# Tensor engine: a set of semaphore waits kept only in the unrolled first and last steps of the software pipeline, dropped from its hardware loop

A Trainium2 kernel in raw Bass, reviewed for correctness before it was run.

## The reference

~~~python
import numpy as np
import jax
import jax.numpy as jnp
def _softmax(x, axis=-1):
    return jax.nn.softmax(x, axis=axis)
def _gelu(x):
    return jax.nn.gelu(x, approximate=True)
def _silu(x):
    return jax.nn.silu(x)
def _sigmoid(x):
    return jax.nn.sigmoid(x)
def _layernorm(x, axis=-1, eps=1e-05):
    m = jnp.mean(x, axis=axis, keepdims=True)
    v = jnp.var(x, axis=axis, keepdims=True)
    return (x - m) / jnp.sqrt(v + eps)
def _scatter_add(tgt, idx, src, axis=0):
    return tgt.at[idx].add(src)
def _segment_sum(src, seg, n):
    return jax.ops.segment_sum(src, seg, n)
kernel_name = 'mk_lm_tower_d1_tok_ids256_r4_a9478b'
def setup_inputs(seed: int=0):
    np.random.seed(seed)
    _w = jnp.asarray
    def _rec_inputs():
        import jax
        import jax.numpy as jnp
        _rk = jax.random.key(seed)
        x = jax.random.randint(jax.random.fold_in(_rk, 1), (128, 128), 0, 100001, jnp.int32)
        return x
    x = _rec_inputs()
    def _L0_tok_setup():
        import jax, jax.numpy as jnp
        import numpy as np
        NUM_ITEMS = 25000
        D = 64
        FOURIER_DIM = 64
        VISIT_DIM = 24
        RESIDUAL_SCALE = 0.1
        LN_EPS = 1e-05
        def _layer_norm(x, gamma, beta):
            mu = jnp.mean(x, axis=-1, keepdims=True)
            var = jnp.mean(jnp.square(x - mu), axis=-1, keepdims=True)
            return (x - mu) * jax.lax.rsqrt(var + LN_EPS) * gamma + beta
        key = jax.random.key(seed)
        ks = jax.random.split(key, 12)
        item_ids = jax.random.randint(ks[0], (128, 512), 0, NUM_ITEMS + 1)
        emb_table = 0.02 * jax.random.normal(ks[1], (NUM_ITEMS + 1, D), dtype=jnp.float32)
        emb_table = emb_table.at[0].set(0.0)
        geo_table = jax.random.normal(ks[2], (NUM_ITEMS + 1, FOURIER_DIM), dtype=jnp.float32)
        visit_table = jax.random.uniform(ks[3], (NUM_ITEMS + 1, VISIT_DIM), dtype=jnp.float32)
        def xavier(k, fan_in, fan_out):
            lim = np.sqrt(6.0 / (fan_in + fan_out))
            return jax.random.uniform(k, (fan_in, fan_out), jnp.float32, -lim, lim)
        w_item = xavier(ks[4], D, D)
        b_item = jnp.zeros((D,), jnp.float32)
        w_geo = xavier(ks[5], FOURIER_DIM, D)
        b_geo = jnp.zeros((D,), jnp.float32)
        w_visit = xavier(ks[6], VISIT_DIM, D)
        b_visit = jnp.zeros((D,), jnp.float32)
        w_fuse = xavier(ks[7], 3 * D, D)
        b_fuse = jnp.zeros((D,), jnp.float32)
        ln_gamma = jnp.ones((D,), jnp.float32)
        ln_beta = jnp.zeros((D,), jnp.float32)
        return dict(item_ids=item_ids, emb_table=emb_table, geo_table=geo_table, visit_table=visit_table, w_item=w_item, b_item=b_item, w_geo=w_geo, b_geo=b_geo, w_visit=w_visit, b_visit=b_visit, w_fuse=w_fuse, b_fuse=b_fuse, ln_gamma=ln_gamma, ln_beta=ln_beta)
    _L0_tok_all = _L0_tok_setup()
    _L0_tok_in = {k: v for k, v in _L0_tok_all.items() if k in ('emb_table', 'geo_table', 'visit_table', 'w_item', 'b_item', 'w_geo', 'b_geo', 'w_visit', 'b_visit', 'w_fuse', 'b_fuse', 'ln_gamma', 'ln_beta')}
    del _L0_tok_all
    def _L0_attn_setup():
        import jax, jax.numpy as jnp
        import numpy as np
        DIM = 64
        HEADS = 4
        HEAD_DIM = DIM // HEADS
        SCALE = HEAD_DIM ** (-0.5)
        key = jax.random.key(seed)
        ks = jax.random.split(key, 9)
        B, N, C = (2, 1024, DIM)
        x = jax.random.normal(ks[0], (B, N, C), dtype=jnp.float32)
        lim = np.sqrt(6.0 / (C + C)).astype(np.float32)
        def w(k):
            return jax.random.uniform(k, (C, C), dtype=jnp.float32, minval=-lim, maxval=lim)
        return {'x': x, 'Wq': w(ks[1]), 'bq': jnp.zeros((C,), jnp.float32), 'Wk': w(ks[2]), 'bk': jnp.zeros((C,), jnp.float32), 'Wv': w(ks[3]), 'bv': jnp.zeros((C,), jnp.float32), 'Wo': w(ks[4]), 'bo': jnp.zeros((C,), jnp.float32)}
    _L0_attn_all = _L0_attn_setup()
    _L0_attn_in = {k: v for k, v in _L0_attn_all.items() if k in ('Wq', 'bq', 'Wk', 'bk', 'Wv', 'bv', 'Wo', 'bo')}
    del _L0_attn_all
    def _L0_ffn_setup():
        import jax, jax.numpy as jnp
        import numpy as np
        B, S, D = (8, 1024, 64)
        H = 4 * D
        CAPACITY = 0.5
        key = jax.random.key(seed)
        ks = jax.random.split(key, 6)
        x = jax.random.normal(ks[0], (B, S, D), dtype=jnp.float32)
        attention_mask = jnp.zeros((B, 1, 1, S), dtype=jnp.float32)
        wr = jax.random.normal(ks[1], (D, 1), dtype=jnp.float32) * 0.02
        br = jnp.zeros((1,), dtype=jnp.float32)
        w1 = jax.random.normal(ks[2], (D, H), dtype=jnp.float32) * 0.02
        b1 = jnp.zeros((H,), dtype=jnp.float32)
        w2 = jax.random.normal(ks[3], (H, D), dtype=jnp.float32) * 0.02
        b2 = jnp.zeros((D,), dtype=jnp.float32)
        return {'x': x, 'attention_mask': attention_mask, 'wr': wr, 'br': br, 'w1': w1, 'b1': b1, 'w2': w2, 'b2': b2}
    _L0_ffn_all = _L0_ffn_setup()
    _L0_ffn_in = {k: v for k, v in _L0_ffn_all.items() if k in ('attention_mask', 'wr', 'br', 'w1', 'b1', 'w2', 'b2')}
    del _L0_ffn_all
    return {'x': x, 'L0_tok_emb_table': _L0_tok_in['emb_table'], 'L0_tok_geo_table': _L0_tok_in['geo_table'], 'L0_tok_visit_table': _L0_tok_in['visit_table'], 'L0_tok_w_item': _L0_tok_in['w_item'], 'L0_tok_b_item': _L0_tok_in['b_item'], 'L0_tok_w_geo': _L0_tok_in['w_geo'], 'L0_tok_b_geo': _L0_tok_in['b_geo'], 'L0_tok_w_visit': _L0_tok_in['w_visit'], 'L0_tok_b_visit': _L0_tok_in['b_visit'], 'L0_tok_w_fuse': _L0_tok_in['w_fuse'], 'L0_tok_b_fuse': _L0_tok_in['b_fuse'], 'L0_tok_ln_gamma': _L0_tok_in['ln_gamma'], 'L0_tok_ln_beta': _L0_tok_in['ln_beta'], 'L0_attn_Wq': _L0_attn_in['Wq'], 'L0_attn_bq': _L0_attn_in['bq'], 'L0_attn_Wk': _L0_attn_in['Wk'], 'L0_attn_bk': _L0_attn_in['bk'], 'L0_attn_Wv': _L0_attn_in['Wv'], 'L0_attn_bv': _L0_attn_in['bv'], 'L0_attn_Wo': _L0_attn_in['Wo'], 'L0_attn_bo': _L0_attn_in['bo'], 'L0_ffn_attention_mask': _L0_ffn_in['attention_mask'], 'L0_ffn_wr': _L0_ffn_in['wr'], 'L0_ffn_br': _L0_ffn_in['br'], 'L0_ffn_w1': _L0_ffn_in['w1'], 'L0_ffn_b1': _L0_ffn_in['b1'], 'L0_ffn_w2': _L0_ffn_in['w2'], 'L0_ffn_b2': _L0_ffn_in['b2']}
def reference(x, L0_tok_emb_table, L0_tok_geo_table, L0_tok_visit_table, L0_tok_w_item, L0_tok_b_item, L0_tok_w_geo, L0_tok_b_geo, L0_tok_w_visit, L0_tok_b_visit, L0_tok_w_fuse, L0_tok_b_fuse, L0_tok_ln_gamma, L0_tok_ln_beta, L0_attn_Wq, L0_attn_bq, L0_attn_Wk, L0_attn_bk, L0_attn_Wv, L0_attn_bv, L0_attn_Wo, L0_attn_bo, L0_ffn_attention_mask, L0_ffn_wr, L0_ffn_br, L0_ffn_w1, L0_ffn_b1, L0_ffn_w2, L0_ffn_b2):
    import jax
    import jax.numpy as jnp
    def _L0_tok_ref(item_ids, emb_table, geo_table, visit_table, w_item, b_item, w_geo, b_geo, w_visit, b_visit, w_fuse, b_fuse, ln_gamma, ln_beta):
        import jax, jax.numpy as jnp
        import numpy as np
        NUM_ITEMS = 25000
        D = 64
        FOURIER_DIM = 64
        VISIT_DIM = 24
        RESIDUAL_SCALE = 0.1
        LN_EPS = 1e-05
        def _layer_norm(x, gamma, beta):
            mu = jnp.mean(x, axis=-1, keepdims=True)
            var = jnp.mean(jnp.square(x - mu), axis=-1, keepdims=True)
            return (x - mu) * jax.lax.rsqrt(var + LN_EPS) * gamma + beta
        gelu = lambda x: jax.nn.gelu(x, approximate=False)
        safe_ids = jnp.clip(item_ids, 0, emb_table.shape[0] - 1)
        item_emb = emb_table[safe_ids]
        fourier_feat = geo_table[safe_ids]
        visit_feat = visit_table[safe_ids]
        item_h = gelu(item_emb @ w_item + b_item)
        geo_h = gelu(fourier_feat @ w_geo + b_geo)
        visit_h = gelu(visit_feat @ w_visit + b_visit)
        cat = jnp.concatenate([item_h, geo_h, visit_h], axis=-1)
        fused = _layer_norm(gelu(cat @ w_fuse + b_fuse), ln_gamma, ln_beta)
        valid_mask = (item_ids != 0)[..., None].astype(fused.dtype)
        fused = fused * valid_mask
        return item_emb + RESIDUAL_SCALE * fused
    def _L0_attn_ref(x, Wq, bq, Wk, bk, Wv, bv, Wo, bo):
        import jax, jax.numpy as jnp
        import numpy as np
        DIM = 64
        HEADS = 4
        HEAD_DIM = DIM // HEADS
        SCALE = HEAD_DIM ** (-0.5)
        B, N, C = x.shape
        x = jnp.clip(x, -10000.0, 10000.0)
        def heads(t):
            return t.reshape(B, N, HEADS, HEAD_DIM).transpose(0, 2, 1, 3)
        q = heads((x @ Wq.T + bq).astype(jnp.float32))
        k = heads((x @ Wk.T + bk).astype(jnp.float32))
        v = heads((x @ Wv.T + bv).astype(jnp.float32))
        attn = jnp.einsum('bhnd,bhmd->bhnm', q, k) * SCALE
        attn = jax.nn.softmax(attn, axis=-1)
        out = jnp.einsum('bhnm,bhmd->bhnd', attn, v)
        out = out.transpose(0, 2, 1, 3).reshape(B, N, C)
        out = out.astype(jnp.bfloat16).astype(jnp.float32)
        return out @ Wo.T + bo
    def _L0_ffn_ref(x, attention_mask, wr, br, w1, b1, w2, b2):
        import jax, jax.numpy as jnp
        import numpy as np
        B, S, D = (8, 1024, 64)
        H = 4 * D
        CAPACITY = 0.5
        b, s, d = x.shape
        weights = (jnp.einsum('bsd,do->bso', x, wr) + br)[..., 0]
        k = max(1, int(CAPACITY * s))
        kk = k - 1 if k > 1 else 1
        _, idx = jax.lax.top_k(weights, k)
        sel_idx = idx[:, :kk]
        sel = jnp.take_along_axis(x, sel_idx[:, :, None], axis=1)
        h = jax.nn.gelu(jnp.einsum('bkd,dh->bkh', sel, w1) + b1)
        y = jnp.einsum('bkh,hd->bkd', h, w2) + b2
        w_sel = jnp.take_along_axis(weights, sel_idx, axis=1)
        y = y * w_sel[..., None]
        batch_idx = jnp.arange(b)[:, None]
        processed = jnp.zeros_like(x).at[batch_idx, sel_idx].set(y)
        return processed + x
    h = _L0_tok_ref(x, L0_tok_emb_table, L0_tok_geo_table, L0_tok_visit_table, L0_tok_w_item, L0_tok_b_item, L0_tok_w_geo, L0_tok_b_geo, L0_tok_w_visit, L0_tok_b_visit, L0_tok_w_fuse, L0_tok_b_fuse, L0_tok_ln_gamma, L0_tok_ln_beta)
    h = h + _L0_attn_ref(_layernorm(h, axis=-1), L0_attn_Wq, L0_attn_bq, L0_attn_Wk, L0_attn_bk, L0_attn_Wv, L0_attn_bv, L0_attn_Wo, L0_attn_bo)
    h = h + _L0_ffn_ref(_layernorm(h, axis=-1), L0_ffn_attention_mask, L0_ffn_wr, L0_ffn_br, L0_ffn_w1, L0_ffn_b1, L0_ffn_w2, L0_ffn_b2)
    return h
_drawn_inputs = setup_inputs
def setup_inputs(seed=0):
    import zlib
    import numpy as np
    out = dict(_drawn_inputs(seed))
    spreads = {'L0_tok_b_item': (0.0, 0.1),
     'L0_tok_b_geo': (0.0, 0.1),
     'L0_tok_b_visit': (0.0, 0.1),
     'L0_tok_b_fuse': (0.0, 0.1),
     'L0_tok_ln_gamma': (1.0, 0.2),
     'L0_tok_ln_beta': (0.0, 0.1),
     'L0_attn_bq': (0.0, 0.652),
     'L0_attn_bk': (0.0, 0.8),
     'L0_attn_bv': (0.0, 0.1),
     'L0_attn_bo': (0.0, 0.1),
     'L0_ffn_b1': (0.0, 0.8),
     'L0_ffn_b2': (0.0, 0.8)}
    factors = {'L0_tok_w_item': 2.709, 'L0_ffn_wr': 8.0, 'L0_ffn_w1': 8.0, 'L0_ffn_w2': 8.0}
    for name, (base, spread) in spreads.items():
        noise = np.random.default_rng([zlib.crc32(name.encode()), seed]).standard_normal(out[name].shape)
        drawn = base * np.exp(spread * noise) if base else spread * noise
        out[name] = jnp.asarray(drawn.astype(out[name].dtype))
    for name, factor in factors.items():
        out[name] = (out[name] * factor).astype(out[name].dtype)
    return out
~~~

## The kernel before

This version passed the check below.

Parts that the change does not touch are left out, as marked.

~~~python
from contextlib import ExitStack
import concourse.bass as bass
from concourse import mybir
F32 = mybir.dt.float32
F32R = mybir.dt.float32r
BF16 = mybir.dt.bfloat16
I32 = mybir.dt.int32
ALU = mybir.AluOpType
ACT = mybir.ActivationFunctionType
AX = mybir.AxisListType.X
P = 128
D = 64
VD = 24
FEAT = 2 * D + VD
HEADS = 4
HD = D // HEADS
HID = 4 * D
GB = 4
NG = P // GB
GT = GB * P
KEEP = P // 2 - 1
LN_EPS = 1e-5
SCALE = HD ** -0.5
LOWEST = -3.0e38
FIRST = 4
TAIL = P - GB * 4
PARTS = ((0, TAIL), (TAIL, P))
DVE_SUMS = ((0, 16), (16, 8), (24, 16), (40, 8), (48, 8), (56, 8), (TAIL, 8), (P - GB, GB))
POOL_SUMS = ((64, 8), (72, 8), (80, 8), (88, 8), (96, 8), (104, 8), (TAIL + 8, 4))
ACT_SCALES = (2, 5)
STORES = "DPDDPDDPPPDPDPD"
SPLIT_ROUNDS = 4
_COLS = [
# ... lines 34 to 43 left out
PACKED = _at
SPLIT = COL["w_1"][1]
def build(nc, ids, table, packed, out):
    with ExitStack() as ctx:
        def sb(name, shape, dt=F32):
            return ctx.enter_context(nc.sbuf_tensor(name, shape, dt))
        def sem(name):
            return ctx.enter_context(nc.semaphore(name))
# ... lines 52 to 69 left out
        R = sb("R", [P, P, D])
        Y = sb("Y", [P, P, D])
        W = sb("W", [P, P])
        idx = [sb(f"idx{p}", [P, GB], I32) for p in range(2)]
        G = [sb(f"G{p}", [P, GB, FEAT]) for p in range(2)]
# ... lines 75 to 97 left out
        V = [sb(f"V{p}", [P, GB, HEADS, HD + 1]) for p in range(2)]
# ... lines 99 to 111 left out
        left = sb("left", [P, P])
        top = sb("top", [P, 8])
        over = sb("over", [P, P])
        equal = sb("equal", [P, P])
        order = sb("order", [P, P])
        room = sb("room", [P, 1])
        coef_t = sb("coef_t", [P, P])
        coef = sb("coef", [P, P])
        bank = [ctx.enter_context(nc.psum_tensor(f"bank{n}", [P, 512], F32)) for n in range(8)]
        ids_in = sem("ids_in")
        consts_in = sem("consts_in")
        consts_ready = sem("consts_ready")
        zeros_ready = sem("zeros_ready")
        bd_zeros_ready = sem("bd_zeros_ready")
        ids_ready = sem("ids_ready")
        gathered = [sem(f"gathered{p}") for p in range(2)]
        k_pair_in = [sem(f"k_pair_in{p}") for p in range(2)]
        q_bd_in = [sem(f"q_bd_in{p}") for p in range(2)]
        S = {n: sem(n) for n in (
            "idx_ready", "gv_ready", "gt_ready", "vt_ready", "gt_out", "vt_out", "ig_ready", "vi_ready",
            "cat_ready", "catv_ready", "fu_ready", "fused_ready", "ft_ready",
            "st1_ready", "mv1_ready", "rs1_ready", "rm1_ready", "t1_ready",
            "u0_ready", "u_ready", "h1_ready", "st2_ready", "mv2_ready", "rs2_ready", "x2_ready",
            "x2h_ready", "x2s_ready", "xt_ready", "x2t_ready", "q_ready", "k_ready", "v_ready",
            "qm_ready", "qs_ready", "kh_ready", "kl_ready", "v_lo_ready", "v_out", "k_bd_in",
            "s_ready", "max_ready", "mt_ready", "max_t_ready", "max_row_in", "st_ready",
            "prob_ready", "pv_ready", "rsum_ready", "o_ready", "ot_ready", "o_t_ready", "wo_ready",
            "h2_ready", "st3_ready", "mv3_ready", "rs3_ready", "x3_ready", "x3h_ready",
            "x3s_ready", "xw_ready", "w_ready", "r_ready", "x3t_ready", "x3t_out", "f1_ready",
            "hid_ready", "f2_ready", "y_ready",
        )}
        wT_ready, topk_step, coefT_ready, cT_ready, coef_ready = (
            sem(n) for n in ("wT_ready", "topk_step", "coefT_ready", "cT_ready", "coef_ready"))
        scaled, summed, pool_scaled, pool_summed = (
            sem(n) for n in ("scaled", "summed", "pool_scaled", "pool_summed"))
        act_scaled = sem("act_scaled")
        stored = sem("stored")
        passed = sem("passed")
        def wait(eng, name, per, g, k=None, alone=False):
            k = per if k is None else k
            if type(g) is int:
                if g < 0:
                    return
                if g >= NG:
                    g, k = NG - 1, per
            eng.wait_ge(S[name], g * per + k)
            if alone and type(g) is not int:
                eng.sem_inc(passed, 1)
        def on(g):
            return type(g) is not int or 0 <= g < NG
        def of(tile, g):
            return tile[:, bass.ds(g * GB, GB)]
        def pipeline(eng, step, ahead=2):
            turns = (NG - ahead - FIRST) // 2
            for i in range(-2, FIRST):
                step(i, i % 2, i // 2)
            with eng.Fori(0, turns) as t:
                for odd in range(2):
                    step(t * 2 + (FIRST + odd), odd, t + FIRST // 2)
            for i in range(FIRST + 2 * turns, NG + 2):
                step(i, i % 2, i // 2)
        def late(i):
            return type(i) is int and i >= NG
        def ffn_bank(d, n):
            return bank[2 - n] if late(d + 1) else bank[7 - n]
        def wo_bank(e):
            return bank[3] if late(e + 1) else bank[6]
        block = ctx.enter_context(nc.Block())
        @block.sync
        def _(sp):
            sp.dma_start(ids_sb[:, :], ids).then_inc(ids_in, 16)
            sp.dma_start(wt[:, :], packed).then_inc(consts_in, 16)
            sp.wait_ge(zeros_ready, 4)
            sp.wait_ge(bd_zeros_ready, 1)
            def step(i, odd, half):
                b, c = i + 1, i
                if on(c):
                    wait(sp, "max_t_ready", 1, c)
                    wait(sp, "st_ready", GB, c - 1)
                    sp.dma_start(max_row[0:1, :, :].rearrange("p b (h q) -> p (b h) q", h=HEADS
                                                              ).bitcast(F32),
                                 max_t[:, :].bitcast(F32)).then_inc(S["max_row_in"], 16)
                if on(b):
                    wait(sp, "kh_ready", 1, b)
                    wait(sp, "s_ready", GB, b - 1)
                    for h in range(HEADS):
                        rows = slice(32 * h, 32 * h + 32)
                        sp.dma_start(k_bd[rows, :, h, :].bitcast(F32),
                                     k_hi[1 - odd][rows, :].rearrange("p (b k) -> p b k", b=GB
                                                                      ).bitcast(F32)
                                     ).then_inc(S["k_bd_in"], 16)
                    wait(sp, "st_ready", GB, b - 2)
                    for pair in range(2):
                        rows = slice(64 * pair, 64 * pair + 64)
                        sp.dma_start(k_pair[1 - odd][0:64, pair, :].bitcast(F32),
                                     k_hi[1 - odd][rows, :].bitcast(F32)
                                     ).then_inc(k_pair_in[1 - odd], 16)
                    wait(sp, "qs_ready", 1, b)
                    for h in range(HEADS):
                        rows = slice(32 * h, 32 * h + 32)
# ... lines 212 to 239 left out
        def _(pool):
            def fetch(g, par):
                pool.tensor_copy(idx[par][:, :], of(idx_all, g)).then_inc(S["idx_ready"], 1)
                wait(pool, "idx_ready", 1, g, alone=True)
                wait(pool, "gt_ready", 1, g - 2, alone=True)
                wait(pool, "gv_ready", 1, g - 2, alone=True)
                wait(pool, "u_ready", 1, g - 2, alone=True)
                for b in range(GB):
                    pool.indirect_dma_start(
                        G[par][:, b, :], None, table,
                        bass.IndirectOffsetOnAxis(ap=idx[par][:, b:b + 1], axis=0),
                    ).then_inc(gathered[par], 16)
            def rstd(mv, rs, src, dst, g):
                wait(pool, src, 1, g, alone=True)
                pool.tensor_scalar(rs[:, :], mv[:, :, 1], LN_EPS, None, ALU.add
                                   ).then_inc(S[dst], 1)
                wait(pool, dst, 2, g, 1, alone=True)
                pool.tensor_tensor(rs[:, :], rs[:, :], minus_half[:, :], ALU.pow
                                   ).then_inc(S[dst], 1)
            def visit(g, par, g_half):
                pool.wait_ge(gathered[par], g_half * 64 + 64)
                wait(pool, "vt_ready", 1, g - 1, alone=True)
                pool.tensor_copy(gv[:, :, :], G[par][:, :, 2 * D:FEAT]).then_inc(S["gv_ready"], 1)
            pool.wait_ge(ids_ready, 2)
# ... lines 264 to 284 left out
            def step(i, odd, half):
# ... lines 286 to 290 left out
                if on(d):
                    wait(pool, "x3_ready", 1, d, alone=True)
                    wait(pool, "w_ready", 1, d - 1, alone=True)
                    pool.tensor_tensor(xw[:, :, :], x3[:, :, :],
                                       w["wr"].unsqueeze(1).to_broadcast([P, GB, D]), ALU.mult
# ... lines 296 to 298 left out
                if on(a):
                    wait(pool, "h1_ready", 1, a - 1, alone=True)
                    pool.tensor_tensor(
                        u0[:, :, :], of(valid, a).unsqueeze(2).to_broadcast([P, GB, D]),
                        b_tenth[:, :].unsqueeze(1).to_broadcast([P, GB, D]), ALU.mult
                    ).then_inc(S["u0_ready"], 1)
                    wait(pool, "u0_ready", 1, a, alone=True)
                    pool.tensor_tensor(u[:, :, :], u0[:, :, :], G[odd][:, :, 0:D], ALU.add
                                       ).then_inc(S["u_ready"], 1)
                if on(nxt):
                    visit(nxt, 1 - odd, half + 1 + odd)
                if on(a):
                    rstd(mv1, rs1, "mv1_ready", "rs1_ready", a)
                    wait(pool, "rs1_ready", 2, a, alone=True)
                    pool.tensor_tensor(rs1[:, :], rs1[:, :], of(valid, a), ALU.mult
                                       ).then_inc(S["rm1_ready"], 1)
                if on(a):
                    rstd(mv2, rs2, "mv2_ready", "rs2_ready", a)
                if type(i) is int and i >= NG - 1:
                    pool.wait_ge(coef_ready, 1)
                    wait(pool, "y_ready", 1, TAIL // GB - 1)
                    for n in {NG - 1: (0,), NG: (1,), NG + 1: (2, 3, 4, 5)}[i]:
                        add_routed(n)
            pipeline(pool, step, ahead=3)
            pool.wait_ge(coef_ready, 2)
            wait(pool, "y_ready", 1, NG - 2)
            add_routed(len(POOL_SUMS) - 1)
        @block.scalar
        def _(act):
            def scale_routed(n):
                act.wait_ge(coef_ready, 1)
                wait(act, "y_ready", 1, TAIL // GB - 1)
                first, count = DVE_SUMS[n]
                for q in range(first, first + count):
# ... lines 333 to 341 left out
            def step(i, odd, half):
                a, b, c, e, d = i + 2, i + 1, i, i - 1, i - 2
                if on(a):
                    wait(act, "gt_ready", 1, a)
                    act.activation(ig_in[:, :], bank[4][:, :], ACT.Copy).then_inc(S["gt_out"], 1)
                    wait(act, "vt_ready", 1, a)
                    act.activation(vi_in[0:GB * VD, :], bank[5][0:GB * VD, 0:P], ACT.Copy
                                   ).then_inc(S["vt_out"], 1)
                    wait(act, "ig_ready", 1, a)
                    act.activation(cat[:, :], bank[6][:, :], ACT.Gelu, bias=w["b_ig"]
                                   ).then_inc(S["cat_ready"], 1)
                    wait(act, "vi_ready", 1, a)
                    act.activation(catv[:, :], bank[7][:, 0:2 * P], ACT.Gelu, bias=w["b_vi"]
                                   ).then_inc(S["catv_ready"], 1)
                if on(a):
                    wait(act, "fu_ready", 1, a)
                    wait(act, "ft_ready", 1, a - 1)
                    act.activation(fused[:, :], bank[6][:, 0:2 * P], ACT.Gelu, bias=w["b_fu"]
                                   ).then_inc(S["fused_ready"], 1)
                if on(b):
                    wait(act, "xt_ready", 1, b)
# ... lines 363 to 369 left out
                if on(b):
                    wait(act, "q_ready", 1, b)
                    wait(act, "qs_ready", 1, b - 1)
                    act.activation(q_mask[:, :].bitcast(F32R), bank[4][:, :], ACT.Identity,
                                   bias=bq_lo[:, :], scale=w["lo_row"]).then_inc(S["qm_ready"], 1)
# ... lines 375 to 389 left out
                if on(d):
                    wait(act, "f2_ready", 1, d - 1)
                    for m in range(2):
                        wait(act, "f1_ready", 2, d, m + 1)
                        act.activation(hid[:, m, :], ffn_bank(d, m)[:, :], ACT.Gelu_apprx_tanh,
                                       bias=w["b_1"][:, m:m + 1]).then_inc(S["hid_ready"], 1)
                for s in range(GB):
                    if on(c):
                        wait(act, "pv_ready", 1, c - 1)
                        wait(act, "st_ready", GB, c, s + 1)
                        act.activation(prob[:, s, :, :].rearrange("p h q -> p (h q)"),
                                       bank[s][:, :], ACT.Exp, scale=SCALE
                                       ).then_inc(S["prob_ready"], 1)
                    if s == 0 and on(e) and not late(i):
                        attention_out(e)
            pipeline(act, step)
        @block.vector
        def _(dve):
            dve.wait_ge(ids_in, 16)
            dve.tensor_scalar(idx_all[:, :], ids_sb[:, :], 0, 25000, ALU.max, ALU.min
                              ).then_inc(ids_ready, 1)
            dve.tensor_scalar(valid[:, :], ids_sb[:, :], 0, None, ALU.not_equal
                              ).then_inc(ids_ready, 1)
            dve.memset(ones_r[:, :].bitcast(F32), 1.0)
# ... lines 414 to 417 left out
            dve.tensor_copy(ident_bf[:, :], ident)
            dve.tensor_scalar(g_tenth[:, :], w["gamma"], 0.1, None, ALU.mult)
            dve.tensor_scalar(b_tenth[:, :], w["beta"], 0.1, None, ALU.mult)
            dve.tensor_tensor(bq_lo[:, :], w["b_q"], w["lo_row"], ALU.mult).then_inc(topk_step, 1)
            dve.wait_ge(topk_step, 1)
# ... lines 423 to 445 left out
            def moments(st, mv, st_done, mv_done, g):
                wait(dve, st_done, 1, g, alone=True)
                for b in range(GB):
                    last = dve.bn_aggr(mv[:, b, :], st[:, b, :])
# ... lines 450 to 469 left out
            def take_weights(part):
                rows = slice(0, PARTS[part][1] - PARTS[part][0])
                dve.wait_ge(wT_ready, part + 1)
                done(dve.tensor_scalar(wt_rank[rows, :], bank[4 * (1 - part)][rows, 0:P],
                                       w["br"][rows, :], None, ALU.add))
            def rounds(part, r0, r1):
                rows = slice(0, PARTS[part][1] - PARTS[part][0])
# ... lines 477 to 480 left out
            def select(part):
                rows = slice(0, PARTS[part][1] - PARTS[part][0])
                done(dve.max(top[rows, :], left[rows, :]))
                least = top[rows, KEEP % 8 - 1:KEEP % 8]
                dve.tensor_scalar(over[rows, :], wt_rank[rows, :], least, None, ALU.is_gt)
                done(dve.tensor_scalar(equal[rows, :], wt_rank[rows, :], least, None,
                                       ALU.is_equal))
                dve.tensor_reduce(room[rows, :], over[rows, :], AX, ALU.add, negate=True)
                done(dve.tensor_tensor_scan(order[rows, :], ones_r[rows, :].bitcast(F32),
                                            equal[rows, :], 0.0, ALU.mult, ALU.add))
                done(dve.tensor_scalar(room[rows, :], room[rows, :], float(KEEP), None, ALU.add))
                done(dve.scalar_tensor_tensor(order[rows, :], order[rows, :], room[rows, :],
                                              equal[rows, :], ALU.is_le, ALU.mult))
# ... lines 494 to 514 left out
            def ffn_out(d):
                wait(dve, "f2_ready", 1, d)
                dve.tensor_tensor(
                    of(Y, d), ffn_bank(d, 0)[:, 0:GB * D].rearrange("p (b d) -> p b d", b=GB),
                    w["b2"].unsqueeze(1).to_broadcast([P, GB, D]), ALU.add
                ).then_inc(S["y_ready"], 1)
            def maxima(c, seqs):
                for s in seqs:
                    wait(dve, "s_ready", GB, c, s + 1)
                    dve.tensor_reduce(neg_max[:, HEADS * s:HEADS * s + HEADS],
                                      bank[s][:, :].rearrange("p (h k) -> p h k", h=HEADS),
                                      AX, ALU.max, negate=True).then_inc(S["max_ready"], 1)
            def step(i, odd, half):
                a, b, c, e, d = i + 2, i + 1, i, i - 1, i - 2
# ... lines 529 to 535 left out
                if on(d):
                    wait(dve, "h2_ready", 1, d, alone=True)
                    stats(kept(d), st3, "st3_ready", d)
                if on(c):
# ... lines 540 to 542 left out
                if on(c):
                    maxima(c, (1,))
                if type(i) is int and i == NG - 2:
                    take_weights(0)
                if on(b):
# ... lines 548 to 565 left out
                if on(e):
# ... lines 567 to 572 left out
                    dve.tensor_tensor(
                        o[:, :, 0:D].rearrange("p b (h d) -> p b h d", h=HEADS), pv[:, :, :, 0:HD],
                        rsum[:, :, :].unsqueeze(3).to_broadcast([P, GB, HEADS, HD]), ALU.mult
                    ).then_inc(S["o_ready"], 1)
                if on(b):
                    wait(dve, "qm_ready", 1, b)
# ... lines 579 to 581 left out
                    dve.scalar_tensor_tensor(q_s[:, :], bank[4][:, :], w["b_q"], q_mask[:, :],
                                             ALU.add, ALU.subtract).then_inc(S["qs_ready"], 1)
                if on(a):
                    wait(dve, "ft_ready", 1, a, alone=True)
                    stats(lambda s: ft[:, s, :], st1, "st1_ready", a)
                if on(b):
# ... lines 588 to 593 left out
                if on(a):
                    moments(st1, mv1, "st1_ready", "mv1_ready", a)
                    wait(dve, "mv1_ready", 1, a)
                    for s in range(GB):
                        last = dve.scalar_tensor_tensor(t1[:, s, :], ft[:, s, :], mv1[:, s, 0:1],
                                                        g_tenth[:, :], ALU.subtract, ALU.mult)
                    last.then_inc(S["t1_ready"], 1)
                if on(b):
                    wait(dve, "v_ready", 1, b)
# ... lines 603 to 612 left out
                                      ).then_inc(S["w_ready"], 1)
                if on(b):
                    wait(dve, "v_lo_ready", 1, b)
                    dve.tensor_tensor(v_new, v_new, v_ps[:, :, 0], ALU.add
                                      ).then_inc(S["v_out"], 1)
                if on(a):
                    wait(dve, "t1_ready", 1, a)
                    wait(dve, "u_ready", 1, a)
                    wait(dve, "rm1_ready", 1, a)
                    for s in range(GB):
                        last = dve.scalar_tensor_tensor(kept(a)(s), t1[:, s, :], rs1[:, s:s + 1],
                                                        u[:, s, :], ALU.mult, ALU.add)
                    last.then_inc(S["h1_ready"], 1)
                if on(a):
                    wait(dve, "h1_ready", 1, a, alone=True)
                    stats(kept(a), st2, "st2_ready", a)
                if type(i) is int and i == NG - 2:
                    rounds(0, 0, SPLIT_ROUNDS)
                if type(i) is int and i == NG - 1:
                    rounds(0, SPLIT_ROUNDS, KEEP // 8)
                    select(0)
                if type(i) is int and i == NG - 1:
                    take_coef(0)
                    wait(dve, "r_ready", 1, TAIL // GB - 1)
                    add_routed(0)
                if on(d) and not late(i):
                    ffn_out(d)
                if type(i) is int and i == NG:
                    add_routed(2)
                    add_routed(3)
            pipeline(dve, step)
            take_weights(1)
            rounds(1, 0, KEEP // 8)
            select(1)
            ffn_out(NG - 2)
            add_routed(5)
            take_coef(1)
            wait(dve, "r_ready", 1, NG - 1)
            add_routed(6)
            ffn_out(NG - 1)
            wait(dve, "y_ready", 1, NG - 1)
            add_routed(7)
        @block.tensor
        def _(pe):
            pe.wait_ge(consts_ready, 1)
            pe.wait_ge(zeros_ready, 3)
            mm = nc.tensor.matmul
            def attention_t(e):
                wait(pe, "o_ready", 1, e)
                wait(pe, "t1_ready", 1, e + 3)
                for s in range(GB):
                    last = mm(bank[5][:, s * P // 2:(s + 1) * P // 2].bitcast(BF16),
                              o[:, s, :], ident_bf[:, :], start=True, stop=True,
                              is_transpose=True)
                last.then_inc(S["ot_ready"], 1)
            def project(e):
                wait(pe, "o_t_ready", 1, e)
                if late(e + 1):
                    wait(pe, "prob_ready", GB, e)
                else:
                    wait(pe, "hid_ready", 2, e - 1)
                for s in range(GB):
                    for n in range(3):
                        last = mm(wo_bank(e)[:, s * D:(s + 1) * D],
                                  o_t[0:D + 1, s * P:(s + 1) * P], wo_part[0:D + 1, n, :],
                                  start=(n == 0), stop=(n == 2))
                last.then_inc(S["wo_ready"], 1)
            def ffn_second(d):
                wait(pe, "hid_ready", 2, d)
                for s in range(GB):
                    for m in range(2):
                        last = mm(ffn_bank(d, 0)[:, s * D:(s + 1) * D],
                                  hid[:, m, s * P:(s + 1) * P], w["w_2"][:, m * D:(m + 1) * D], start=(m == 0), stop=(m == 1))
                last.then_inc(S["f2_ready"], 1)
            def weights_t(part):
                first, end = PARTS[part]
                wait(pe, "w_ready", 1, end // GB - 1)
                wait(pe, "v_out", 1, NG - 2 + part)
                mm(bank[4 * (1 - part)][0:end - first, 0:P], W[:, first:end], ident,
                   start=True, stop=True, is_transpose=True).then_inc(wT_ready, 1)
            def coefficients(part):
                rows = slice(0, PARTS[part][1] - PARTS[part][0])
                pe.wait_ge(coefT_ready, part + 1)
                mm(bank[4][:, rows], coef_t[rows, :], ident[rows, rows],
                   start=True, stop=True, is_transpose=True).then_inc(cT_ready, 1)
            def values(e, odd, seqs):
                for s in seqs:
                    for h in range(HEADS):
                        at = (s * HEADS + h) * (HD + 1)
                        last = mm(bank[5][:, at:at + HD + 1], prob[:, s, h, :],
                                  V[1 - odd][:, s, h, :], start=True, stop=True)
                return last
            def scores_t(c, odd, seqs):
                for s in seqs:
                    tok = slice(s * P, (s + 1) * P)
                    mm(bank[s][:, :], ones_r[:, :], max_row[:, s, :], start=True, stop=False)
                    for pair in range(2):
                        last = mm(bank[s][:, pair * 2 * P:(pair + 1) * 2 * P],
                                  k_pair[odd][:, pair, tok],
                                  q_bd[odd][:, s, pair, :, :].rearrange("p h q -> p (h q)"),
                                  start=False, stop=(pair == 1))
                    last.then_inc(S["st_ready"], 1)
            def step(i, odd, half):
                a, b, c, e, d = i + 2, i + 1, i, i - 1, i - 2
                if type(i) is int and i == NG - 2:
                    weights_t(0)
                if type(i) is int and i == NG + 1:
                    weights_t(1)
                if on(a):
                    pe.wait_ge(gathered[odd], (half + 1) * 64 + 64)
                    wait(pe, "v_out", 1, a - 2)
                    for s in range(GB):
                        last = mm(bank[4][:, s * P:(s + 1) * P], G[odd][:, s, 0:2 * D], ident,
                                  start=True, stop=True, is_transpose=True)
                    last.then_inc(S["gt_ready"], 1)
                if on(a):
                    wait(pe, "gv_ready", 1, a)
                    wait(pe, "t1_ready", 1, a - 1)
                    wait(pe, "o_t_ready", 1, a - 4)
                    mm(bank[5][0:GB * VD, 0:P], gv[:, :, :].rearrange("p b d -> p (b d)"), ident,
                       start=True, stop=True, is_transpose=True).then_inc(S["vt_ready"], 1)
                if on(c):
                    wait(pe, "k_bd_in", 64, c)
                    wait(pe, "qs_ready", 1, c)
                    for s in range(GB):
                        wait(pe, "prob_ready", GB, c - 1, s + 1)
                        mm(bank[s][:, :], q_s[:, s * P:(s + 1) * P],
                           k_bd[:, s, :, :].rearrange("p h k -> p (h k)"), start=True, stop=True
                           ).then_inc(S["s_ready"], 1)
                if on(a):
                    wait(pe, "gt_out", 1, a)
                    wait(pe, "h2_ready", 1, a - 4)
                    mm(bank[6][:, :], w["w_ig"], ig_in[:, :], start=True, stop=True
                       ).then_inc(S["ig_ready"], 1)
                if on(e):
                    wait(pe, "prob_ready", GB, e)
                    wait(pe, "v_out", 1, e)
                    wait(pe, "vt_out", 1, e + 3)
                    values(e, odd, (0,))
                if on(a):
                    wait(pe, "vt_out", 1, a)
                    wait(pe, "y_ready", 1, a - 5)
                    for n in range(2):
                        last = mm(bank[7][:, n * P:(n + 1) * P],
                                  w["w_vi"][0:GB * VD, n * P:(n + 1) * P], vi_in[0:GB * VD, :],
                                  start=True, stop=True)
                    last.then_inc(S["vi_ready"], 1)
                if on(e):
                    values(e, odd, (1,))
                if on(a):
                    wait(pe, "catv_ready", 1, a)
                    mm(bank[6][:, 0:2 * P], w["w_fv"], catv[:, :], start=True, stop=False)
                    for n, wf in enumerate(("w_fe", "w_fo")):
                        last = mm(bank[6][:, 0:2 * P], w[wf],
                                  cat[:, :].rearrange("p (r s q) -> p s r q", r=2, s=2)[:, n],
                                  start=False, stop=(n == 1))
                    last.then_inc(S["fu_ready"], 1)
                if on(b):
                    wait(pe, "x2s_ready", 1, b)
                    wait(pe, "gt_out", 1, b + 1)
                    for s in range(GB):
                        last = mm(bank[4][:, s * P:(s + 1) * P],
                                  x2s[:, s, :, :].rearrange("p k d -> p (k d)").bitcast(F32),
                                  ident, start=True, stop=True, is_transpose=True)
                    last.then_inc(S["xt_ready"], 1)
                if on(e):
                    values(e, odd, (2,))
                if on(c):
                    wait(pe, "max_ready", GB, c)
                    mm(bank[0][:, 0:P], neg_max[:, :], ident, start=True, stop=True,
                       is_transpose=True).then_inc(S["mt_ready"], 1)
                if on(b):
                    wait(pe, "x2t_ready", 1, b)
                    mm(bank[4][:, :], hi["w_q"], x2t[:, :], start=True, stop=False)
                    mm(bank[4][:, :], lo["w_q"], x2t[:, :], start=False, stop=True
                       ).then_inc(S["q_ready"], 1)
                if on(e):
                    values(e, odd, (3,)).then_inc(S["pv_ready"], 1)
                if on(d):
                    wait(pe, "x3s_ready", 1, d)
                    wait(pe, "catv_ready", 1, d + 4)
                    for s in range(GB):
                        last = mm(ffn_bank(d, 0)[:, s * P:(s + 1) * P],
                                  x3s[:, s, :, :].rearrange("p k d -> p (k d)").bitcast(F32),
                                  ident, start=True, stop=True, is_transpose=True)
                    last.then_inc(S["x3t_ready"], 1)
                if on(b):
                    wait(pe, "max_ready", GB, b - 1)
                    mm(bank[3][:, :], hi["w_k"], x2t[:, :], start=True, stop=False)
                    mm(bank[3][:, :], lo["w_k"], x2t[:, :], start=False, stop=True
                       ).then_inc(S["k_ready"], 1)
                if on(e) and late(i):
                    attention_t(e)
                    project(e)
                if type(i) is int and i == NG + 1:
                    ffn_second(NG - 2)
                if on(a):
                    wait(pe, "fused_ready", 1, a)
                    wait(pe, "o_ready", 1, a - 3)
                    for n in range(2):
                        last = mm(bank[5][:, n * P:(n + 1) * P], fused[:, n * P:(n + 1) * P],
                                  ident, start=True, stop=True, is_transpose=True)
                    last.then_inc(S["ft_ready"], 1)
                if on(d):
                    wait(pe, "x3t_out", 1, d)
                    wait(pe, "fused_ready", 1, d + 4)
                    for m in range(2):
                        cols = slice(m * P, (m + 1) * P)
                        mm(ffn_bank(d, m)[:, :], hi["w_1"][:, cols], x3t[:, :],
                           start=True, stop=False)
                        mm(ffn_bank(d, m)[:, :], lo["w_1"][:, cols], x3t[:, :],
                           start=False, stop=True
                           ).then_inc(S["f1_ready"], 1)
                if on(c):
                    wait(pe, "max_row_in", 16, c)
                    pe.wait_ge(q_bd_in[odd], half * 128 + 128)
                    pe.wait_ge(k_pair_in[odd], half * 64 + 64)
                    scores_t(c, odd, (0,))
                if on(b):
                    wait(pe, "qs_ready", 1, b)
                    for s in range(GB):
                        last = mm(bank[4][:, s * P:(s + 1) * P], x2t[:, s * P:(s + 1) * P],
                                  v_parts[:, :, :].rearrange("p k d -> p (k d)"),
                                  start=True, stop=True)
                    last.then_inc(S["v_ready"], 1)
                if on(c):
                    scores_t(c, odd, (1, 2))
                    if type(c) is int and c == NG - 1:
                        coefficients(0)
                    wait(pe, "kl_ready", 1, c + 1)
                    scores_t(c, odd, (3,))
                if on(e) and not late(i):
                    attention_t(e)
                if on(d) and not late(i):
                    ffn_second(d)
                if on(e) and not late(i):
                    project(e)
            pipeline(pe, step)
            coefficients(1)
            ffn_second(NG - 1)
def kernel(x, L0_tok_emb_table, L0_tok_geo_table, L0_tok_visit_table, L0_tok_w_item,
           L0_tok_b_item, L0_tok_w_geo, L0_tok_b_geo, L0_tok_w_visit, L0_tok_b_visit,
           L0_tok_w_fuse, L0_tok_b_fuse, L0_tok_ln_gamma, L0_tok_ln_beta, L0_attn_Wq, L0_attn_bq,
           L0_attn_Wk, L0_attn_bk, L0_attn_Wv, L0_attn_bv, L0_attn_Wo, L0_attn_bo,
           L0_ffn_attention_mask, L0_ffn_wr, L0_ffn_br, L0_ffn_w1, L0_ffn_b1, L0_ffn_w2,
           L0_ffn_b2):
    import numpy as np
    import concourse.bacc as bacc
    from concourse.bass_utils import run_bass_kernel_spmd
    c = {n: np.zeros((P, b - a), np.float32) for n, (a, b) in COL.items()}
    def per_head(wt):
        wt = wt.reshape(wt.shape[0], HEADS, 1, HD)
        return np.broadcast_to(wt, (wt.shape[0], HEADS, 2, HD)).reshape(wt.shape[0], P)
    for n, src in (("w_q", L0_attn_Wq), ("w_k", L0_attn_Wk)):
# ... lines 867 to 895 left out
    }
    nc = bacc.Bacc("TRN2", target_bir_lowering=False, num_devices=1)
    args = [nc.dram_tensor(n, a.shape, mybir.dt.from_np(a.dtype), kind="ExternalInput").ap()
            for n, a in arrays.items()]
    out = nc.dram_tensor("out", (P, P, D), F32, kind="ExternalOutput").ap()
# ... lines 901 to 904 left out
~~~

## The change

The tensor engine's step issues many semaphore waits, and in the steady state a good number of them repeat what an earlier wait on the same queue already guarantees. A helper, `ends`, issues a wait only when the group index is a Python integer, that is, in the unrolled steps at both ends where a neighbouring stage may be absent. Inside `Fori` the index is a register and the wait is dropped. The arithmetic and the data flow stay as they were, and the tensor queue has fewer instructions per group.

~~~diff
--- before.py
+++ after.py
@@ -156,8 +156,11 @@
                     g, k = NG - 1, per
             eng.wait_ge(S[name], g * per + k)
             if alone and type(g) is not int:
                 eng.sem_inc(passed, 1)
+        def ends(eng, name, per, g, k=None, alone=False):
+            if type(g) is int:
+                wait(eng, name, per, g, k, alone)
         def on(g):
             return type(g) is not int or 0 <= g < NG
         def of(tile, g):
             return tile[:, bass.ds(g * GB, GB)]
@@ -657,9 +660,9 @@
             pe.wait_ge(consts_ready, 1)
             pe.wait_ge(zeros_ready, 3)
             mm = nc.tensor.matmul
             def attention_t(e):
-                wait(pe, "o_ready", 1, e)
+                ends(pe, "o_ready", 1, e)
                 wait(pe, "t1_ready", 1, e + 3)
                 for s in range(GB):
                     last = mm(bank[5][:, s * P // 2:(s + 1) * P // 2].bitcast(BF16),
                               o[:, s, :], ident_bf[:, :], start=True, stop=True,
@@ -667,11 +670,11 @@
                 last.then_inc(S["ot_ready"], 1)
             def project(e):
                 wait(pe, "o_t_ready", 1, e)
                 if late(e + 1):
-                    wait(pe, "prob_ready", GB, e)
+                    ends(pe, "prob_ready", GB, e)
                 else:
-                    wait(pe, "hid_ready", 2, e - 1)
+                    ends(pe, "hid_ready", 2, e - 1)
                 for s in range(GB):
                     for n in range(3):
                         last = mm(wo_bank(e)[:, s * D:(s + 1) * D],
                                   o_t[0:D + 1, s * P:(s + 1) * P], wo_part[0:D + 1, n, :],
@@ -726,15 +729,15 @@
                                   start=True, stop=True, is_transpose=True)
                     last.then_inc(S["gt_ready"], 1)
                 if on(a):
                     wait(pe, "gv_ready", 1, a)
-                    wait(pe, "t1_ready", 1, a - 1)
+                    ends(pe, "t1_ready", 1, a - 1)
                     wait(pe, "o_t_ready", 1, a - 4)
                     mm(bank[5][0:GB * VD, 0:P], gv[:, :, :].rearrange("p b d -> p (b d)"), ident,
                        start=True, stop=True, is_transpose=True).then_inc(S["vt_ready"], 1)
                 if on(c):
                     wait(pe, "k_bd_in", 64, c)
-                    wait(pe, "qs_ready", 1, c)
+                    ends(pe, "qs_ready", 1, c)
                     for s in range(GB):
                         wait(pe, "prob_ready", GB, c - 1, s + 1)
                         mm(bank[s][:, :], q_s[:, s * P:(s + 1) * P],
                            k_bd[:, s, :, :].rearrange("p h k -> p (h k)"), start=True, stop=True
@@ -744,15 +747,15 @@
                     wait(pe, "h2_ready", 1, a - 4)
                     mm(bank[6][:, :], w["w_ig"], ig_in[:, :], start=True, stop=True
                        ).then_inc(S["ig_ready"], 1)
                 if on(e):
-                    wait(pe, "prob_ready", GB, e)
-                    wait(pe, "v_out", 1, e)
-                    wait(pe, "vt_out", 1, e + 3)
+                    ends(pe, "prob_ready", GB, e)
+                    ends(pe, "v_out", 1, e)
+                    ends(pe, "vt_out", 1, e + 3)
                     values(e, odd, (0,))
                 if on(a):
                     wait(pe, "vt_out", 1, a)
-                    wait(pe, "y_ready", 1, a - 5)
+                    ends(pe, "y_ready", 1, a - 5)
                     for n in range(2):
                         last = mm(bank[7][:, n * P:(n + 1) * P],
                                   w["w_vi"][0:GB * VD, n * P:(n + 1) * P], vi_in[0:GB * VD, :],
                                   start=True, stop=True)
@@ -768,9 +771,9 @@
                                   start=False, stop=(n == 1))
                     last.then_inc(S["fu_ready"], 1)
                 if on(b):
                     wait(pe, "x2s_ready", 1, b)
-                    wait(pe, "gt_out", 1, b + 1)
+                    ends(pe, "gt_out", 1, b + 1)
                     for s in range(GB):
                         last = mm(bank[4][:, s * P:(s + 1) * P],
                                   x2s[:, s, :, :].rearrange("p k d -> p (k d)").bitcast(F32),
                                   ident, start=True, stop=True, is_transpose=True)
@@ -789,16 +792,16 @@
                 if on(e):
                     values(e, odd, (3,)).then_inc(S["pv_ready"], 1)
                 if on(d):
                     wait(pe, "x3s_ready", 1, d)
-                    wait(pe, "catv_ready", 1, d + 4)
+                    ends(pe, "catv_ready", 1, d + 4)
                     for s in range(GB):
                         last = mm(ffn_bank(d, 0)[:, s * P:(s + 1) * P],
                                   x3s[:, s, :, :].rearrange("p k d -> p (k d)").bitcast(F32),
                                   ident, start=True, stop=True, is_transpose=True)
                     last.then_inc(S["x3t_ready"], 1)
                 if on(b):
-                    wait(pe, "max_ready", GB, b - 1)
+                    ends(pe, "max_ready", GB, b - 1)
                     mm(bank[3][:, :], hi["w_k"], x2t[:, :], start=True, stop=False)
                     mm(bank[3][:, :], lo["w_k"], x2t[:, :], start=False, stop=True
                        ).then_inc(S["k_ready"], 1)
                 if on(e) and late(i):
@@ -814,9 +817,9 @@
                                   ident, start=True, stop=True, is_transpose=True)
                     last.then_inc(S["ft_ready"], 1)
                 if on(d):
                     wait(pe, "x3t_out", 1, d)
-                    wait(pe, "fused_ready", 1, d + 4)
+                    ends(pe, "fused_ready", 1, d + 4)
                     for m in range(2):
                         cols = slice(m * P, (m + 1) * P)
                         mm(ffn_bank(d, m)[:, :], hi["w_1"][:, cols], x3t[:, :],
                            start=True, stop=False)
~~~

## The check

The check is the build for the chip, then a run in the instruction-level simulator with its race detector on. The run must end, and the outputs must be finite and agree with the reference within bounds. The ways it can end:

A. it passes
B. a data race: two accesses to the same memory (SBUF, PSUM or DRAM) that nothing orders, a PSUM bank conflict among them
C. a semaphore race: a wait that different increments can meet, or an increment or clear that is not ordered with a wait and can change what the wait sees
D. deadlock or hang: instructions wait on each other for ever, whether the build finds the cycle, the simulator stops, or the run times out
E. NaN or inf turns up in an output or on the way
F. wrong values: finite, but they differ from the reference by more than the check allows
G. a read of memory that was never written or still holds another tile's data, or an access out of bounds
H. the build refuses the kernel: no space, an operand or instruction that the hardware rules do not allow, or a check of the builder such as low-precision accumulation
I. the chip stops the program with an error

## The review, before the run

`pipeline(pe, step)` has `turns = (32-2-4)//2 = 13`. Steps -2..3 and 30..33 are unrolled and keep every wait. Steps 4..29 run in `Fori` and lose the `ends` waits. In the loop a=i+2, b=i+1, c=i, e=i-1, d=i-2, so each dropped wait needs an earlier tensor-queue wait that implies it. Increments are untouched, and completion in order within one engine is already relied on (`last.then_inc`).

**Dropped waits that are implied**
- `o_ready` e in `attention_t`: the same step already waits `o_ready` a-3 = e before the `fused` transposes. `t1_ready` e+3 also follows `o` in the Vector queue.
- `hid_ready` e-1 in `project`: `ffn_second(d)` comes just before it and waits `hid_ready` 2, d with d = e-1.
- `t1_ready` a-1 before the visit transpose: `attention_t` of step i-1 waited for (i-2)+3 = i+1 = a-1. At i=4, unrolled step 3 did so.
- `qs_ready` c: the V matmuls of step i-1 waited `qs_ready` b, which is this c. Unrolled step 3 covers the first trip.
- `prob_ready` GB, e: the score loop waits on c-1 = e up to s+1 = 4.
- `v_out` e: the step opens with `v_out` a-2 = i, which is later than e.
- `gt_out` b+1, `catv_ready` d+4, `max_ready` b-1 and `fused_ready` d+4: each equals a wait placed earlier in the same step, on a or c.
- `y_ready` a-5 = i-3 (bank 7): `ffn_out(i-3)` ends Vector step i-1. `h2_ready` a-4 = i-2 is awaited before `ig` and appears to be produced at the start of Vector step i. The producer is in omitted lines, so this is likely rather than proved.

**The doubtful one: `vt_out` e+3, before `values(e, odd, (0,))`**

Here e+3 = i+2 = a, the group whose visit transpose has just gone into bank 5 in this step: `mm(bank[5][0:GB * VD, 0:P], ...)`, partitions 0..95, columns 0..127. The Scalar engine reads exactly that with `act.activation(vi_in[0:GB * VD, :], bank[5][0:GB * VD, 0:P], ACT.Copy)` and then increments `vt_out`.

`values(e, odd, (0,))` writes `bank[5][:, at:at+HD+1]` with at = 0, 17, 34, 51: columns 0..67 on all partitions. The two footprints overlap.

The remaining `wait(pe, "vt_out", 1, a)` stands after this call, ahead of the `vi` matmuls. It protects `values(e, odd, (1,))` onward, not sequence 0.

The waits still ahead of the call are:
- `gathered`, `v_out` i, `gv_ready` a, `o_t_ready` i-2, `k_bd_in` c
- `prob_ready` i-1: Scalar step i-1, where the newest visit copy is for a-1
- `gt_out` a: the Scalar instruction immediately before the visit copy, so it does not cover the copy
- `h2_ready` i-2: Vector work that does not need Scalar's visit copy of group a

None follows `vt_out` a. For i=4, sequence 0 of group 3 may be written while the Scalar engine still reads the visit transpose of group 6.

In time, the 512-column `ig` matmul sits between `gt_out` and `values`, so the Scalar copy will usually finish first and the numbers would probably be right. That is a delay, not an order. The Trainium skill, "PSUM — Partial Sum Buffer", says TensorE writing and ScalarE reading one bank and quadrant together raises a collision error and that the reader mostly gets wrong data. A race detector that follows semaphores should report this pair.

**Other risks**
- Deadlock: waits are only removed, and no increment or new cycle is added.
- Semaphore race: engine counters that are waited on each appear to have one producer. Refills of `k_bd`, `max_row`, `k_pair` and the gathers still follow tensor increments that come after the kept waits.
- Build, shapes, dtypes and initialisation are unchanged.

The place deserving least trust is sequence 0 of `values` on bank 5 in the loop.

A 11%, B 82%, C 2%, D 1%, E 1%, F 1%, G 1%, H 0.5%, I 0.5%.

Forecast: B

## The result

The version failed with a data race.

~~~text
PsumBankConflict: PSUM bank conflict (core 0): PE WRITE(bank5) and the earlier Activation READ(bank5) both use PSUM bank 5, partitions 0-31, and nothing orders them: the earlier instruction is Activation instruction #76 and engine PE is only synchronized with Activation instructions through #75. Two engines may not access one 2048-byte PSUM bank within the same 32-partition quadrant at the same time, reads included and whether or not their bytes overlap (here partitions 0-95 on Activation and 0-127 on PE): the bank is one single-ported RAM per partition and the hardware does not arbitrate. On trn2 the NEFF runs to completion and NRT reports TRAINIUM_NC_ERROR_TYPE_PSUM_COLLISION (NRT_EXEC_COMPLETED_WITH_ERR, code 1004), a colliding read can return corrupted data and a colliding Activation or DVE write is mostly dropped; measured for every pairing of a PE write, an Activation read or write and a DVE read or write in one block, clean across quadrants and across banks. Order the two with a semaphore wait, or put them on different banks. (neuron-cc's scheduler fences such pairs, in a pass concourse does not run; Tile serializes the accesses to each PSUM bank.)
Prior Instruction I-1082 : ACT Activation wait:S[vt_ready]>=R[Activation_tmp_1077] out=[dt.float32@vi_in_set:[[128, 96], [1, 128]]] in=[dt.float32@bank5_set:[[512, 96], [1, 128]], 0, 1, 0] func=ActivationFunctionType.Copy  update:S[vt_out]++1
Current Instruction I-3028 :  PE Matmult out=[dt.float32@bank5_set:[[512, 128], [1, 17]]] in=[dt.float32@V1_set:[[272, 128], [1, 17]], dt.float32@prob_set:[[2048, 128], [1, 128]]] start_tensor_calc=True stop_tensor_calc=True tile_size=(128, 128) tile_position=(0, 0) 
~~~

## The repair

A later version passed the same check. Against the failing version:

~~~diff
--- before.py
+++ after.py
@@ -744,19 +744,19 @@
                            ).then_inc(S["s_ready"], 1)
                 if on(a):
                     wait(pe, "gt_out", 1, a)
                     wait(pe, "h2_ready", 1, a - 4)
                     mm(bank[6][:, :], w["w_ig"], ig_in[:, :], start=True, stop=True
                        ).then_inc(S["ig_ready"], 1)
                 if on(e):
                     ends(pe, "prob_ready", GB, e)
                     ends(pe, "v_out", 1, e)
-                    ends(pe, "vt_out", 1, e + 3)
+                    wait(pe, "vt_out", 1, e + 3)
                     values(e, odd, (0,))
                 if on(a):
                     wait(pe, "vt_out", 1, a)
                     ends(pe, "y_ready", 1, a - 5)
                     for n in range(2):
                         last = mm(bank[7][:, n * P:(n + 1) * P],
                                   w["w_vi"][0:GB * VD, n * P:(n + 1) * P], vi_in[0:GB * VD, :],
                                   start=True, stop=True)
                     last.then_inc(S["vi_ready"], 1)
~~~

## Why

**The fault.** The helper `ends` drops a wait whenever the group index is not a Python integer, that is, in every step that `Fori` runs. The harmful use is `ends(pe, "vt_out", 1, e + 3)`, directly ahead of `values(e, odd, (0,))`.

In step i, e is i-1 and a is i+2, so e+3 equals a. The wait was about the visit transpose of the same step:

1. The tensor engine writes the transpose with `mm(bank[5][0:GB * VD, 0:P], gv[...], ident, ...)` and increments `vt_ready`.
2. The Scalar engine waits for that. It reads `bank[5][0:GB * VD, 0:P]` into `vi_in` and increments `vt_out` when the read is done.
3. The tensor engine runs `values` for sequence 0, which writes `bank[5][:, at:at + HD + 1]` with at = 0, 17, 34 and 51.

GB * VD is 96, so the read covers partitions 0-95 and columns 0-127. The write covers partitions 0-127 and columns 0-67. The two share three quadrants of bank 5, and bytes as well.

In the loop no wait left ahead of the call tells the tensor engine that step 2 has finished. The surviving `wait(pe, "vt_out", 1, a)` stands after the call. It protects the `vi` matmuls and sequences 1 to 3, but not sequence 0.

The nearest kept wait before the call on the Scalar engine's work of this group is `wait(pe, "gt_out", 1, a)`. It covers the copy into `ig_in`, which the Scalar queue issues just ahead of the copy into `vi_in`. This fits the message: the tensor engine is synchronized "only … through #75", and the unordered read is #76.

The message names both parties. The earlier one is the `Copy` into `vi_in_set`, whose wait value sits in a register, so it belongs to the loop. The later one is a 17-column matmul from `V1_set` and `prob_set` into `bank5_set`. `V[1 - odd]` is V1 when odd is 0, so this is the first of the two steps in a loop trip.

**The repair.** One line changes: `ends(pe, "vt_out", 1, e + 3)` becomes `wait(pe, "vt_out", 1, e + 3)`. Register-indexed steps again wait for group a's copy before sequence 0 is written. This is a cure, because the semaphore now orders the read before the write. Nothing is hidden from the checker.

With that line back, the later `wait(pe, "vt_out", 1, a)` is the repeated one inside the loop, since e+3 = a. Dropping it there instead would be the saving that this pair of waits allows (not run).

The other conversions to `ends` stay in the repaired version, which passed. That includes `prob_ready` and `v_out` beside the repaired line, and `y_ready` a-5 just below it. They had no part in the failure.

**What the evidence does not settle.** The message prints no column offset for the matmul, though the missing order starts at sequence 0. It reports missing order and not a wrong value, so no run shows whether the outputs of the failing version would have differed.

## On a chip

Yes, it could do harm. By the Trainium skill's page on PSUM, a TensorE write and a ScalarE read that overlap in time in one bank and quadrant raise a collision error (status 1004), and the read mostly returns wrong data. Here that read feeds `vi_in`; whether the two would in fact overlap on a chip was not run. The `ig` matmul between the `gt_out` wait and `values` gives a delay but no order.

## The review in hindsight

The forecast was right, in both letter and place. The deciding step was to compare positions in the queue as well as values: "The remaining `wait(pe, "vt_out", 1, a)` stands after this call, ahead of the `vi` matmuls." A match on e+3 = a alone would have made the dropped wait look like a duplicate.

The review then listed every wait left ahead of the call in the step. It noted that `gt_out` covers only "the Scalar instruction immediately before the visit copy", which agrees with the tool's #75 and #76. It also set aside the argument from timing with "That is a delay, not an order."

Its entry for `y_ready`, which rests on `h2_ready`, was marked as likely rather than proved, because the producer of `h2_ready` is in omitted lines. The repaired version keeps that drop and passed.

## What to carry to other kernels

When a wait is removed as a duplicate, find the wait that replaces it and check that it comes before the first access it must protect on that queue; an equal count on a later line protects nothing earlier. Where two waits on one queue name the same semaphore and the same value, the later one is the candidate to drop, after checking that the earlier one runs whenever the later one does. A semaphore set by the instruction just before the one that matters does not cover it. For PSUM, check every engine that touches the bank and quadrant, reads included, and do not accept the length of the work in between as order.
